# Padding rows of the routed-expert tiles: pad constant, its staging buffer, the pad scatter and the height of the output tensor

A Trainium2 kernel in raw Bass for eight cores, reviewed for correctness before it was run.

## The reference

~~~python
import numpy as np
import jax
import jax.numpy as jnp
def _softmax(x, axis=-1):
    return jax.nn.softmax(x, axis=axis)
def _gelu(x):
    return jax.nn.gelu(x, approximate=True)
def _silu(x):
    return jax.nn.silu(x)
def _sigmoid(x):
    return jax.nn.sigmoid(x)
def _layernorm(x, axis=-1, eps=1e-5):
    m = jnp.mean(x, axis=axis, keepdims=True)
    v = jnp.var(x, axis=axis, keepdims=True)
    return (x - m) / jnp.sqrt(v + eps)
def _scatter_add(tgt, idx, src, axis=0):
    return tgt.at[idx].add(src)
def _segment_sum(src, seg, n):
    return jax.ops.segment_sum(src, seg, n)
kernel_name = 'mk_seq_preln_d1_jaxref_1024_e26363'
def setup_inputs(seed: int = 0):
    np.random.seed(seed)
    _w = jnp.asarray
    def _L0_attn_setup():
        import math
        import jax, jax.numpy as jnp
        import numpy as np
        D_MODEL = 1024
        N_HEADS = 16
        HEAD_DIM = D_MODEL // N_HEADS
        B, L = (2, 2048)
        EPS = 1e-05
        def _gammas():
            return jnp.array([1.0 - 2.0 ** (-5 - math.floor(8 * i / N_HEADS)) for i in range(N_HEADS)], dtype=jnp.float32)
        def _decay_mask(seq_len):
            idx = jnp.arange(seq_len)
            diff = idx[:, None] - idx[None, :]
            g = _gammas()[:, None, None]
            pow_ = g ** jnp.maximum(diff, 0).astype(jnp.float32)
            return jnp.where(diff >= 0, pow_, 0.0)
        key = jax.random.key(seed)
        ks = jax.random.split(key, 7)
        s = 1.0 / math.sqrt(D_MODEL)
        x = jax.random.normal(ks[0], (B, L, D_MODEL), dtype=jnp.float32)
        Wq = jax.random.normal(ks[1], (N_HEADS, D_MODEL, HEAD_DIM), dtype=jnp.float32) * s
        Wk = jax.random.normal(ks[2], (N_HEADS, D_MODEL, HEAD_DIM), dtype=jnp.float32) * s
        Wv = jax.random.normal(ks[3], (N_HEADS, D_MODEL, HEAD_DIM), dtype=jnp.float32) * s
        gn_weight = jnp.ones((D_MODEL,), dtype=jnp.float32)
        gn_bias = jnp.zeros((D_MODEL,), dtype=jnp.float32)
        Wout = jax.random.normal(ks[4], (D_MODEL, D_MODEL), dtype=jnp.float32) * s
        return {'x': x, 'Wq': Wq, 'Wk': Wk, 'Wv': Wv, 'gn_weight': gn_weight, 'gn_bias': gn_bias, 'Wout': Wout}
    _L0_attn_in = _L0_attn_setup()
    def _L0_ffn_setup():
        import jax, jax.numpy as jnp
        import numpy as np
        B, S, H = (2, 4096, 1024)
        E, K, I = (8, 2, 1408)
        key = jax.random.key(seed)
        ks = jax.random.split(key, 9)
        sc = 0.02
        return {'hidden_states': jax.random.normal(ks[0], (B, S, H), jnp.float32), 'gate_w': jax.random.normal(ks[1], (E, H), jnp.float32) * sc, 'w_gate': jax.random.normal(ks[2], (E, H, I), jnp.float32) * sc, 'w_up': jax.random.normal(ks[3], (E, H, I), jnp.float32) * sc, 'w_down': jax.random.normal(ks[4], (E, I, H), jnp.float32) * sc, 'sw_gate': jax.random.normal(ks[5], (H, I), jnp.float32) * sc, 'sw_up': jax.random.normal(ks[6], (H, I), jnp.float32) * sc, 'sw_down': jax.random.normal(ks[7], (I, H), jnp.float32) * sc, 'shared_gate_w': jax.random.normal(ks[8], (1, H), jnp.float32) * sc}
    _L0_ffn_in = _L0_ffn_setup()
    _d = {
        "L0_attn_x": _L0_attn_in["x"],
        "L0_attn_Wq": _L0_attn_in["Wq"],
        "L0_attn_Wk": _L0_attn_in["Wk"],
        "L0_attn_Wv": _L0_attn_in["Wv"],
        "L0_attn_gn_weight": _L0_attn_in["gn_weight"],
        "L0_attn_gn_bias": _L0_attn_in["gn_bias"],
        "L0_attn_Wout": _L0_attn_in["Wout"],
        "L0_ffn_gate_w": _L0_ffn_in["gate_w"],
        "L0_ffn_w_gate": _L0_ffn_in["w_gate"],
        "L0_ffn_w_up": _L0_ffn_in["w_up"],
        "L0_ffn_w_down": _L0_ffn_in["w_down"],
        "L0_ffn_sw_gate": _L0_ffn_in["sw_gate"],
        "L0_ffn_sw_up": _L0_ffn_in["sw_up"],
        "L0_ffn_sw_down": _L0_ffn_in["sw_down"],
        "L0_ffn_shared_gate_w": _L0_ffn_in["shared_gate_w"],
    }
    _x0 = _d["L0_attn_x"]
    _d["L0_attn_x"] = jax.random.normal(jax.random.fold_in(jax.random.key(seed), 1), (8, 4096, 1024), dtype=_x0.dtype)
    del _x0
    return _d
def reference(L0_attn_x, L0_attn_Wq, L0_attn_Wk, L0_attn_Wv, L0_attn_gn_weight, L0_attn_gn_bias, L0_attn_Wout, L0_ffn_gate_w, L0_ffn_w_gate, L0_ffn_w_up, L0_ffn_w_down, L0_ffn_sw_gate, L0_ffn_sw_up, L0_ffn_sw_down, L0_ffn_shared_gate_w):
    def _L0_attn_ref(x, Wq, Wk, Wv, gn_weight, gn_bias, Wout):
        import math
        import jax, jax.numpy as jnp
        import numpy as np
        D_MODEL = 1024
        N_HEADS = 16
        HEAD_DIM = D_MODEL // N_HEADS
        B, L = (2, 2048)
        EPS = 1e-05
        def _gammas():
            return jnp.array([1.0 - 2.0 ** (-5 - math.floor(8 * i / N_HEADS)) for i in range(N_HEADS)], dtype=jnp.float32)
        def _decay_mask(seq_len):
            idx = jnp.arange(seq_len)
            diff = idx[:, None] - idx[None, :]
            g = _gammas()[:, None, None]
            pow_ = g ** jnp.maximum(diff, 0).astype(jnp.float32)
            return jnp.where(diff >= 0, pow_, 0.0)
        Bq, Lq, _ = x.shape
        Q = jnp.einsum('bld,hde->bhle', x, Wq)
        K = jnp.einsum('bld,hde->bhle', x, Wk)
        V = jnp.einsum('bld,hde->bhle', x, Wv)
        Dm = _decay_mask(Lq)
        scores = jnp.einsum('bhle,bhme->bhlm', Q, K) * Dm[None] / math.sqrt(HEAD_DIM)
        out = jnp.einsum('bhlm,bhme->bhle', scores, V)
        combined = out.transpose(0, 2, 1, 3).reshape(Bq, Lq, D_MODEL)
        c = combined.transpose(0, 2, 1).reshape(Bq, N_HEADS, HEAD_DIM, Lq)
        mean = jnp.mean(c, axis=(2, 3), keepdims=True)
        var = jnp.var(c, axis=(2, 3), keepdims=True)
        c = (c - mean) / jnp.sqrt(var + EPS)
        c = c.reshape(Bq, D_MODEL, Lq)
        c = c * gn_weight[None, :, None] + gn_bias[None, :, None]
        combined = c.transpose(0, 2, 1)
        return combined @ Wout
    def _L0_ffn_ref(hidden_states, gate_w, w_gate, w_up, w_down, sw_gate, sw_up, sw_down, shared_gate_w):
        import jax, jax.numpy as jnp
        import numpy as np
        B, S, H = (2, 4096, 1024)
        E, K, I = (8, 2, 1408)
        b, s, h = hidden_states.shape
        x = hidden_states.reshape(-1, h)
        logits = jnp.einsum('th,eh->te', x, gate_w)
        probs = jax.nn.softmax(logits.astype(jnp.float32), axis=-1)
        topk_w, topk_i = jax.lax.top_k(probs, K)
        topk_w = topk_w / jnp.sum(topk_w, axis=-1, keepdims=True)
        combine = jnp.sum(jax.nn.one_hot(topk_i, E, dtype=topk_w.dtype) * topk_w[..., None], axis=1)
        combine = combine.astype(x.dtype)
        g = jnp.einsum('th,ehi->eti', x, w_gate)
        u = jnp.einsum('th,ehi->eti', x, w_up)
        eo = jnp.einsum('eti,eih->eth', jax.nn.silu(g) * u, w_down)
        out = jnp.einsum('te,eth->th', combine, eo)
        sg = jax.nn.sigmoid(jnp.einsum('th,oh->to', x, shared_gate_w))
        so = jax.nn.silu(x @ sw_gate) * (x @ sw_up) @ sw_down
        out = out + sg * so
        return out.reshape(b, s, h)
    x = L0_attn_x
    x = x + _L0_attn_ref(_layernorm(x, axis=-1), L0_attn_Wq, L0_attn_Wk, L0_attn_Wv, L0_attn_gn_weight, L0_attn_gn_bias, L0_attn_Wout)
    x = x + _L0_ffn_ref(_layernorm(x, axis=-1), L0_ffn_gate_w, L0_ffn_w_gate, L0_ffn_w_up, L0_ffn_w_down, L0_ffn_sw_gate, L0_ffn_sw_up, L0_ffn_sw_down, L0_ffn_shared_gate_w)
    return x
~~~

## The kernel before

This version failed with a data race:

~~~text
RaceCondition: Single-core race (core 0)
READ(out) without proper synchronization with prior op WRITE(out) that updates r_acc to 144, but this READ only waited on r_acc >= 128. Both are SDMA packets (numbered per (queue, engine) ring, over the whole run, in the order their producers registered them): prior is packet #120 on SWDGE queue 0 (qPoolDynamic) engine 0; current is packet #121 on SWDGE queue 0 (qPoolDynamic) engine 0: same ring (engine 0), but no packet from #120 up to (not including) #121 carries DMB, and a bit on the later packet itself orders nothing before it. Remedy: DMB on the earlier packet (or one between them) if the [cut]
Prior Instruction I-18233 :  PL DMACopy out=[dt.float32@out_set:[[1024, 4224], [1, 1024]]] in=[dt.float32@r_y_set:[[2048, 128], [1, 1024]], dt.int32@r_meta_set:[[32, 128], [1, 1]], R[Pool_last_index]] queue=qPoolDynamic mode=Copy oob_is_err=True cce_op=AluOpType.add single_packet=False ant_dge_precooked=False  update:S[r_acc]+=16
Current Instruction I-18236 :  PL DMACopy out=[dt.float32@out_set:[[1024, 4224], [1, 1024]]] in=[dt.float32@r_y_set+1024:[[2048, 128], [1, 1024]], dt.int32@r_meta_set+16:[[32, 128], [1, 1]], R[Pool_last_index]] queue=qPoolDynamic mode=Copy oob_is_err=True cce_op=AluOpType.add single_packet=False ant_dge_precooked=False  update:S[r_acc]+=16
~~~

Parts that the change does not touch are left out, as marked.

~~~python
import math
import contextlib
import numpy as np
import ml_dtypes
import concourse.bass as bass
import concourse.mybir as mybir
from concourse.bass_utils import run_bass_kernel_spmd
F32 = mybir.dt.float32
BF16 = mybir.dt.bfloat16
I32 = mybir.dt.int32
U32 = mybir.dt.uint32
AF = mybir.ActivationFunctionType
ALU = mybir.AluOpType
AX = mybir.AxisListType
L, D, NH, HE = 4096, 1024, 16, 64
C = 128
SC = 512
NSC = L // SC
NCC = SC // C
IFF = 1408
NIT = IFF // 128
NTILE = L // SC
EPS = 1e-5
GNN = float(HE * L)
ENGINES = ("tensor", "vector", "scalar", "sync", "gpsimd")
ROW = D + 32
RT = 256
REG = L + RT
WSLOT = 8 * IFF
def _gammas64():
    return np.array([1.0 - 2.0 ** (-5 - math.floor(8 * i / NH)) for i in range(NH)],
                    dtype=np.float64)
class Sem:
    def __init__(self, nc, es, name):
        self.h = es.enter_context(nc.semaphore(name))
        self.n = 0
    def up(self, k=1):
        self.n += k
        return self.h, self.n
class Emitter:
    def __init__(self, nc):
        self.nc = nc
        self.q = {k: [] for k in ENGINES}
    def __call__(self, eng, fn):
        self.q[eng].append(fn)
    def flush_block(self):
        with self.nc.Block() as block:
            for name in ENGINES:
                fns = self.q[name]
                if fns:
                    getattr(block, name)(lambda e, fns=tuple(fns): [f(e) for f in fns])
        self.q = {k: [] for k in ENGINES}
def build_nc():
    nc = bass.Bass("TRN2", target_bir_lowering=False)
    x_h = nc.dram_tensor("x", [L, D], F32, kind="ExternalInput").ap()
    wq_h = nc.dram_tensor("wq", [D, D], F32, kind="ExternalInput")
    wk_h = nc.dram_tensor("wk", [D, D], F32, kind="ExternalInput")
    wv_h = nc.dram_tensor("wv", [D, D], F32, kind="ExternalInput")
    wout_h = nc.dram_tensor("wout", [D, D], F32, kind="ExternalInput")
    gate9_h = nc.dram_tensor("gate9", [D, 9], F32, kind="ExternalInput")
    wg_h = nc.dram_tensor("wg", [8, D, IFF], F32, kind="ExternalInput")
    wu_h = nc.dram_tensor("wu", [8, D, IFF], F32, kind="ExternalInput")
    wd_h = nc.dram_tensor("wd", [8, IFF, D], F32, kind="ExternalInput")
    swg_h = nc.dram_tensor("swg", [D, IFF], F32, kind="ExternalInput")
    swu_h = nc.dram_tensor("swu", [D, IFF], F32, kind="ExternalInput")
    swd_h = nc.dram_tensor("swd", [IFF, D], F32, kind="ExternalInput")
    dmask_h = nc.dram_tensor("dmask", [C, NH * C], BF16, kind="ExternalInput").ap()
    gcols_h = nc.dram_tensor("gcols", [C, 2 * NH], F32, kind="ExternalInput").ap()
    gnwb_h = nc.dram_tensor("gnwb", [C, 16], F32, kind="ExternalInput").ap()
    eye_h = nc.dram_tensor("eye", [C, C], BF16, kind="ExternalInput").ap()
    fcst_h = nc.dram_tensor("fcst", [C, 20], F32, kind="ExternalInput").ap()
    tri_h = nc.dram_tensor("tri", [C, 2 * C], BF16, kind="ExternalInput").ap()
    pad_h = nc.dram_tensor("pad", [C, ROW // 2], F32, kind="ExternalInput").ap()
    out_h = nc.dram_tensor("out", [L + C, D], F32, kind="ExternalOutput").ap()
    comb_h = nc.dram_tensor("comb", [L, D], BF16, kind="Internal").ap()
    wbf_h = nc.dram_tensor("wbf", [24, C, WSLOT], BF16, kind="Internal").ap()
    xs_h = nc.dram_tensor("xs", [8 * REG, ROW // 2], F32, kind="Internal").ap()
    g64 = _gammas64()
    gC_imm = [float(np.float32(g64[h] ** C)) for h in range(NH)]
    es = contextlib.ExitStack()
    sb = lambda name, shape, dt: es.enter_context(nc.sbuf_tensor(name, shape, dt))
    wout_bf = sb("wout_bf", [C, 8 * D], BF16)
    gate9_bf = sb("gate9_bf", [C, 8 * 9], BF16)
    s12 = sb("s12", [C, 16], F32)
    w01 = sb("w01", [C, 2 * WSLOT], BF16)
    sems = {}
    for name in ("sld", "gld", "sst", "sc1", "pet", "vct", "peq", "vcq",
                 "pea", "vca", "vst", "scst", "pgn", "vgn", "scg2", "scku", "sctb"):
        sems[name] = Sem(nc, es, name)
    S = lambda k: sems[k]
    em = Emitter(nc)
    def emit_ln_sc(src, dst, per_tt_wait=None):
        ss = S("sc1")
        def s_ln(sc):
            for tt in range(4):
                if per_tt_wait is not None:
                    w = per_tt_wait[tt]
                    sc.wait_ge(S(w[0]).h, w[1])
                if tt >= 1:
                    sc.drain()
                sc.activation(sqdump[:, :], src[:, tt * D:(tt + 1) * D], AF.Identity,
                              accum_out=cols[:, tt:tt + 1])
                sc.drain()
                sc.activation(sqdump[:, :], src[:, tt * D:(tt + 1) * D], AF.Square,
                              accum_out=cols[:, 4 + tt:5 + tt])
            sc.drain()
            sc.mul(cols[:, 8:12], cols[:, 0:4], 1.0 / D)
            sc.drain()
            for tt in range(4):
                sc.mul(cols[:, 16 + tt:17 + tt], cols[:, 8 + tt:9 + tt],
                       cols[:, 8 + tt:9 + tt])
            sc.drain()
            sc.mul(cols[:, 16:20], cols[:, 16:20], -1.0)
            sc.mul(cols[:, 20:24], cols[:, 4:8], 1.0 / D)
            sc.drain()
            for tt in range(4):
                sc.add(cols[:, 20 + tt:21 + tt], cols[:, 20 + tt:21 + tt],
                       cols[:, 16 + tt:17 + tt])
            sc.drain()
            sc.activation(cols[:, 16:20], cols[:, 20:24], AF.Ln, bias=cst[:, 0:1])
            sc.drain()
            sc.activation(cols[:, 12:16], cols[:, 16:20], AF.Exp, scale=cst[:, 1:2])
            sc.mul(cols[:, 24:28], cols[:, 8:12], -1.0)
            sc.drain()
            for tt in range(4):
                sc.mul(cols[:, 24 + tt:25 + tt], cols[:, 24 + tt:25 + tt],
                       cols[:, 12 + tt:13 + tt])
            sc.drain()
            for tt in range(4):
                ins = sc.activation(dst[:, tt * D:(tt + 1) * D],
                                    src[:, tt * D:(tt + 1) * D], AF.Identity,
                                    scale=cols[:, 12 + tt:13 + tt],
                                    bias=cols[:, 24 + tt:25 + tt])
            ins.then_inc(ss.h, 1)
        ss.n += 1
        em("scalar", s_ln)
        return ss.n
    with contextlib.ExitStack() as p1es:
        sb1 = lambda name, shape, dt: p1es.enter_context(nc.sbuf_tensor(name, shape, dt))
        ps1 = lambda name, shape, dt: p1es.enter_context(nc.psum_tensor(name, shape, dt))
        eye = sb1("eye_sb", [C, C], BF16)
        gnwb = sb1("gnwb_sb", [C, 16], F32)
# ... lines 143 to 206 left out
        em.flush_block()
        def emit_t512a(src, dst, wait_sem=None, wait_tgt=0):
            pe, vc = S("pet"), S("vct")
            for dt in range(8):
                reg = psb[:, (dt % 2) * 1024:(dt % 2) * 1024 + 512]
                def ttr(t, dt=dt, reg=reg, w=(wait_sem if dt == 0 else None),
                        wt=wait_tgt, banktgt=vc.n - 1):
                    if w is not None:
                        t.wait_ge(S(w).h, wt)
                    if banktgt >= 1:
# ... lines 217 to 266 left out
        for c in range(NSC):
# ... lines 268 to 281 left out
            em("tensor", lambda t, tgt=att_done_prev: (t.wait_ge(S("vca").h, tgt)
                                                       if tgt else None))
            emit_t512a(xln_bf, xlnT, wait_sem="sc1", wait_tgt=ln_done)
            tr_done = S("vct").n
# ... lines 286 to 290 left out
            for gidx, (kind, idx) in enumerate(groups):
                bk = bank(gidx % 2)
                def tqkv(t, kind=kind, idx=idx, bk=bk, gidx=gidx,
                         trtgt=tr_done,
                         banktgt=(evac_tgts[gidx - 2] if gidx >= 2 else None),
                         atgt=att_done_prev):
                    if gidx == 0:
                        t.wait_ge(S("vct").h, trtgt)
                        if atgt:
                            t.wait_ge(S("vca").h, atgt)
                    if banktgt is not None:
                        t.wait_ge(S(banktgt[0]).h, banktgt[1])
                    for dt in range(8):
# ... lines 304 to 574 left out
            v.tensor_copy(bcast[:, :], bank(2)[:, 0:32])
            v.drain()
            for half in range(2):
                rows = slice(half * HE, (half + 1) * HE)
                v.tensor_mul(s12[rows, 0:8], bcast[rows, 16 + half:32:2], gnwb[rows, 0:8])
            v.drain()
            for half in range(2):
                rows = slice(half * HE, (half + 1) * HE)
                v.tensor_mul(s12[rows, 8:16], bcast[rows, half:16:2], s12[rows, 0:8])
            v.drain()
            ins = v.tensor_sub(s12[:, 8:16], gnwb[:, 8:16], s12[:, 8:16])
            ins.then_inc(S("vgn").h, 1)
        S("vgn").n += 1
        em("vector", gn_v3)
        gn_done = S("vgn").n
        em.flush_block()
    with contextlib.ExitStack() as p2es:
        sb2 = lambda name, shape, dt: p2es.enter_context(nc.sbuf_tensor(name, shape, dt))
        emit_ffn(nc, es, em, sb2, dict(
            x=x_h, comb=comb_h, out=out_h, wbf=wbf_h, xs=xs_h, pad=pad_h, swd=swd_h,
            fcst=fcst_h, tri=tri_h), w01, wout_bf, gate9_bf, s12, shw, cv)
        em.flush_block()
    es.close()
    return nc
def emit_ffn(nc, es, em, sb2, dr, w01, wout_bf, gate9_bf, s12, shw, cv):
    sem = lambda name: Sem(nc, es, name)
    psum = es.enter_context(nc.psum_tensor("ffn_ps", [C, 8 * 512], F32))
    bank = lambda i: psum[:, i * 512:(i + 1) * 512]
    fcst = sb2("fcst_sb", [C, 20], F32)
    iota8 = fcst[:, 0:8]
    ebase = fcst[:, 8:16]
    ptok = fcst[:, 16:20]
    tri = sb2("tri_sb", [C, 2 * C], BF16)
    tbl = sb2("tbl", [C, 3, 8], I32)
    padp = sb2("padp", [C, 16], I32)
    w234 = sb2("w234", [C, 3 * WSLOT], BF16)
    wslot = [w01[:, 0:WSLOT], w01[:, WSLOT:2 * WSLOT]] + \
            [w234[:, i * WSLOT:(i + 1) * WSLOT] for i in range(3)]
    ld = sem("f_ld")
    wsem = [sem("f_w%d" % i) for i in range(6)]
    xl = [sem("f_x0"), sem("f_x1")]
    cl = sem("f_comb")
    tx = [sem("f_tx0"), sem("f_tx1")]
    st = [sem("f_st0"), sem("f_st1")]
    sct = sem("f_sct")
    padw = [sem("f_pad%d" % e) for e in range(8)]
    p_w, p_gu, p_dn, p_rt, p_rk = (sem("f_" + k) for k in ("pw", "pgu", "pdn", "prt", "prk"))
    v_aff, v_w, v_h, v_dn, v_nw, v_lg, v_arg, v_m, v_rk, v_pos, v_cnt, v_pad = (
        sem("f_v" + k) for k in ("aff", "w", "h", "dn", "nw", "lg", "arg", "m", "rk", "pos", "cnt", "pad"))
    a_si, a_nm, a_ex = (sem("f_a" + k) for k in ("si", "nm", "ex"))
    def wait(e, tok):
        if tok is not None and tok[1] > 0:
            e.wait_ge(tok[0], tok[1])
    t_ld = ld.up(32)
    def ld_const(s):
        s.dma_start(out=fcst[:, :], in_=dr["fcst"]).then_inc(ld.h, 16)
        s.dma_start(out=tri[:, :], in_=dr["tri"]).then_inc(ld.h, 16)
    em("sync", ld_const)
    swd_s = sem("f_swd")
    t_wd = swd_s.up(16)
    def ld_swd(g):
        g.dma_start(out=wslot[2], in_=bass.AP(dr["swd"], 0, [[D, C], [C * D, NIT], [1, D]])
                    ).then_inc(swd_s.h, 16)
    em("gpsimd", ld_swd)
    with contextlib.ExitStack() as des:
        sb3 = lambda name, shape, dt: des.enter_context(nc.sbuf_tensor(name, shape, dt))
        x1a = sb3("x1a", [C, 4 * D], F32)
        combT = sb3("combT", [C, 8, SC], BF16)
        padv = combT[:, 0:3, :].rearrange("p a b -> p (a b)")[:, 0:ROW].bitcast(F32)
        xT2a = sb3("xln2T0", [C, 8, SC], BF16)
        xrow = sb3("xrow", [C, 4, ROW], BF16)
        si = sb3("sh_si", [C, 2, SC], BF16)
        x1b = sb3("x1b", [C, 4 * D], F32)
        x1 = [x1a, x1b]
        xrowF = xrow[:, :, :].bitcast(F32)
        metaF = xrow[:, :, D:ROW].bitcast(F32)
        metaI = xrow[:, :, D:ROW].bitcast(I32)
        xT2 = [xT2a, sb3("xln2T1", [C, 8, SC], BF16)]
        h_sb = sb3("sh_h", [C, NIT, SC], BF16)
        bst = sb3("bst", [C, 4, 2, 6], F32)
        mv = sb3("mv", [C, 4, 2], F32)
        nw = sb3("nw", [C, 6, 4], F32)
        lgs = sb3("lgs", [C, 4, 9], F32)
        mx = sb3("mx", [C, 4, 8], F32)
        mi = sb3("mi", [C, 4, 8], U32)
        mif = sb3("mif", [C, 4, 2], F32)
        arg = sb3("arg", [C, 8], F32)
        ex = sb3("ex", [C, 8], F32)
        wr = sb3("wr", [C, 8], F32)
        w2 = sb3("w2", [C, 4], F32)
        oh = [sb3("oh%d" % i, [C, 4, 8], F32) for i in range(2)]
        tmp = [sb3("rtmp%d" % i, [C, 4, 8], F32) for i in range(2)]
        msk = sb3("msk", [C, 32], BF16)
        rk = sb3("rk", [C, 2, 4, 8], F32)
        base = sb3("base", [C, 5, 8], F32)
        posf = sb3("posf", [C, 8], F32)
        posi = sb3("posi", [C, 8], I32)
        tblf = sb3("tblf", [C, 16], F32)
        def v_init(v):
            v.memset(metaF, 0.0)
            wait(v, t_ld)
            v.tensor_copy(base[:, 4, :], ebase)
            v.drain()
        em("vector", v_init)
        def load_x(t):
            tok = xl[t % 2].up(64)
            def f(s):
                for tt in range(4):
                    s.dma_start(out=x1[t % 2][:, tt * D:(tt + 1) * D],
                                in_=dr["x"][t * SC + tt * C:t * SC + (tt + 1) * C, :]
                                ).then_inc(xl[t % 2].h, 16)
            em("sync", f)
            return tok
        def load_combT(t, after):
            tok = cl.up(16)
            def f(s):
                wait(s, after)
                s.dma_start_transpose(out=combT[:, :, :],
                                      in_=dr["comb"][t * SC:(t + 1) * SC, :]).then_inc(cl.h, 16)
            em("sync", f)
            return tok
        def load_pad(after):
            def f(s):
                wait(s, after)
                s.dma_start(out=padv, in_=dr["pad"]).then_inc(ld.h, 16)
            em("sync", f)
            return ld.up(16)
        def affine(t, loaded):
            def f(v):
                wait(v, loaded)
                for dt in range(8):
                    i = v.tensor_scalar(combT[:, dt, :], combT[:, dt, :], s12[:, dt:dt + 1],
                                        s12[:, 8 + dt:9 + dt], ALU.mult, ALU.add)
                i.then_inc(v_aff.h, 1)
            em("vector", f)
            return v_aff.up()
        wbank_free = [None, None]
        def wout(t, ready, x_loaded):
            toks = []
            for g in range(8):
                tl, dc = g // 2, g % 2
                free = wbank_free[g % 2]
                def pe(q, g=g, tl=tl, dc=dc, free=free):
                    if g == 0:
                        wait(q, ready)
                    wait(q, free)
                    for dt in range(8):
                        i = q.matmul(bank(g % 2), combT[:, dt, tl * C:(tl + 1) * C],
                                     wout_bf[:, dt * D + dc * 512:dt * D + (dc + 1) * 512],
                                     start=(dt == 0), stop=(dt == 7))
                    i.then_inc(p_w.h, 1)
                em("tensor", pe)
                done = p_w.up()
                def ve(v, g=g, tl=tl, dc=dc, done=done):
                    if g == 0:
                        wait(v, x_loaded)
                    wait(v, done)
                    xs_ = x1[t % 2][:, tl * D + dc * 512:tl * D + (dc + 1) * 512]
                    v.tensor_add(xs_, xs_, bank(g % 2)).then_inc(v_w.h, 1)
                    v.drain()
                    v.bn_stats(bst[:, tl, dc, :], xs_)
                    if dc == 1:
                        v.drain()
                        v.bn_aggr(mv[:, tl, :], bst[:, tl, :, :])
                em("vector", ve)
                wbank_free[g % 2] = v_w.up()
            last_pe = (p_w.h, p_w.n)
            def newton(v):
                v.drain()
                ve_, sh, y, a, b, nb = (nw[:, k, :] for k in range(6))
                v.tensor_scalar_add(ve_, mv[:, :, 1], EPS)
                v.drain()
                v.tensor_scalar(sh.bitcast(I32), ve_.bitcast(I32), 1, None, ALU.logical_shift_right)
                v.drain()
                v.tensor_scalar(y.bitcast(I32), sh.bitcast(I32), -1.0, float(0x5f3759df),
                                ALU.mult, ALU.add)
                v.drain()
                for _ in range(3):
                    v.scalar_tensor_tensor(a, y, -0.5, y, ALU.mult, ALU.mult)
                    v.drain()
                    v.tensor_tensor(b, a, ve_, ALU.mult)
                    v.drain()
                    v.scalar_tensor_tensor(y, b, 1.5, y, ALU.add, ALU.mult)
                    v.drain()
                v.scalar_tensor_tensor(nb, mv[:, :, 0], -1.0, y, ALU.mult,
                                       ALU.mult).then_inc(v_nw.h, 1)
            em("vector", newton)
            return last_pe, v_nw.up()
        def norm(t, rstd, rows_free):
            toks = []
            for tl in range(4):
                def f(a, tl=tl):
                    if tl == 0:
# ... lines 768 to 782 left out
        def router_logits(t, xt_ready):
# ... lines 784 to 798 left out
            def v1(v):
# ... lines 800 to 807 left out
                v.tensor_sub(arg[:, 0:4], mx[:, :, 1], mx[:, :, 0])
                v.tensor_scalar(arg[:, 4:8], lgs[:, :, 8], -1.0, None, ALU.mult).then_inc(v_arg.h, 1)
                for b in range(4):
                    v.max_index(mi[:, b, :], mx[:, b, :], lgs[:, b, 0:8])
# ... lines 812 to 852 left out
        def router_rank_v(t, done):
            t_rk, t_pos = v_rk.up(), v_pos.up()
            t_cnt = v_cnt.up() if t == NTILE - 1 else None
            if t_cnt is not None:
                v_pad.up()
            def v2(v):
# ... lines 859 to 874 left out
                v.tensor_copy(posi[:, :], posf[:, :]).then_inc(v_pos.h, 1)
                if t_cnt is not None:
                    v.tensor_tensor(tblf[:, 0:16].rearrange("p (e b) -> p e b", b=2),
                                    base[:, 4, :].unsqueeze(2).to_broadcast([C, 8, 2]),
# ... lines 879 to 881 left out
                    v.tensor_copy(padp[:, :], tblf[:, 0:16]).then_inc(v_pad.h, 1)
                    v.tensor_scalar_add(tbl[:, 0, :], rk[:, 1, 0, :], float(RT - 1))
                    v.drain()
                    v.tensor_scalar(tbl[:, 1, :], tbl[:, 0, :], 8, None, ALU.logical_shift_right)
                    v.drain()
                    v.tensor_scalar(rk[:, 1, 0, :], tbl[:, 1, :], 1.0, None, ALU.max)
                    v.drain()
                    v.scalar_tensor_tensor(rk[:, 1, 1, :], rk[:, 1, 0, :], float(RT), ebase,
                                           ALU.mult, ALU.add)
                    v.reduce_sum(rk[:, 1, 2, 0:1], rk[:, 1, 0, :], axis=AX.X)
# ... lines 892 to 899 left out
            def gs(g):
                wait(g, t_pos)
                for b in range(4):
                    for k in range(2):
                        g.indirect_dma_start(
                            out=dr["xs"],
                            out_offset=bass.IndirectOffsetOnAxis(
                                ap=posi[:, k * 4 + b:k * 4 + b + 1], axis=0),
                            in_=xrowF[:, b, :], in_offset=None).then_inc(sct.h, 16)
            em("gpsimd", gs)
            return t_sct, t_cnt
        h_hist = [None, None]
        def gate_up(t, xt_ready, after_it):
            for it in range(NIT):
# ... lines 914 to 937 left out
                if it in after_it:
                    after_it[it]()
        dn_free = [None, None]
        def down(t):
            h_done = h_hist[-1]
# ... lines 943 to 971 left out
        def store(t, store_toks):
            def f(s):
                for tl in range(4):
                    wait(s, store_toks[tl])
                    s.dma_start(out=dr["out"][t * SC + tl * C:t * SC + (tl + 1) * C, :],
                                in_=x1[t % 2][:, tl * D:(tl + 1) * D]).then_inc(st[t % 2].h, 16)
            em("sync", f)
        x_tok = {0: load_x(0)}
        comb_tok = load_combT(0, None)
        x_tok[1] = load_x(1)
        wtok = {}
        def load_w(eng, slot, piece, ap, waits):
            tok = wsem[slot].up(16)
            def f(q):
                for w_ in waits:
                    wait(q, w_)
                q.dma_start(out=ap, in_=dr["wbf"][piece]).then_inc(wsem[slot].h, 16)
            em(eng, f)
            return tok
        wtok[(0, 0)] = load_w("sync", 3, 0, wslot[3], [cv[0]])
        wtok[(0, 1)] = load_w("sync", 4, 1, wslot[4], [])
        aff = affine(0, comb_tok)
        wpe, rstd = wout(0, aff, x_tok[0])
        xt_tok = {0: norm(0, rstd, None)}
        t_m = router_logits(0, xt_tok[0])
        sct_tok = {}
        st_tok = {}
        for t in range(NTILE):
            nxt = t + 1 < NTILE
            st8 = {}
            if nxt:
                comb_tok = load_combT(t + 1, wpe)
            else:
                pad_tok = load_pad(wpe)
            def rank_pe():
                st8["rk"] = router_rank_pe(t, t_m)
            def rank_v():
                sct_tok[t], st8["cnt"] = router_rank_v(t, st8["rk"])
            def aff_next():
                if nxt:
                    st8["aff"] = affine(t + 1, comb_tok)
            gate_up(t, xt_tok[t], {1: rank_pe, 3: rank_v, 6: aff_next})
            if nxt:
                wpe, rstd = wout(t + 1, st8["aff"], x_tok[t + 1])
                xt_tok[t + 1] = norm(t + 1, rstd, sct_tok[t])
            st_tok[t], store_toks = down(t)
            if nxt:
                t_m = router_logits(t + 1, xt_tok[t + 1])
            store(t, store_toks)
            if t + 2 < NTILE:
                em("sync", lambda s, tok=st_tok[t]: wait(s, tok))
                x_tok[t + 2] = load_x(t + 2)
        cnt_tok = st8["cnt"]
        pad = padv
        dn_done = (v_dn.h, v_dn.n)
        wout_done = wpe
    w5t = sb2("w5", [C, WSLOT], BF16)
    wslot = wslot + [w5t[:, :]]
    xT = sb2("r_xT", [C, 8, RT], BF16)
    h = sb2("r_h", [C, NIT, RT], BF16)
    rsi = sb2("r_si", [C, 4, RT], BF16)
    ysb = sb2("r_y", [C, 2, D], F32)
    meta_f = sb2("r_meta", [C, 2, (ROW - D) // 2], F32)
    meta_i = meta_f[:, :, :].bitcast(I32)
    r_xfull, r_xfree, r_gu, r_si, r_h, r_y, r_yfull, r_yfree, r_mfull, r_mfree, r_acc = (
        es.enter_context(nc.semaphore("r_" + k)) for k in
        ("xfull", "xfree", "gu", "si", "h", "y", "yfull", "yfree", "mfull", "mfree", "acc"))
    take = lambda q, s_, k=1: q.wait_ge(s_, k).then_inc(s_, -k)
    t_pad = [padw[e].up(32) for e in range(8)]
    out_stored = [(st[i].h, st[i].n) for i in range(2)]
    def expert_tiles(q):
        n = q.alloc_register("n_tiles")
        for e in range(8):
            q.reg_load(n, tbl[0:1, 0, e:e + 1])
            yield e, n
    wtok[(0, 2)] = load_w("sync", 5, 2, wslot[5], [st_tok[NTILE - 2], wout_done] + t_pad)
    def pool_pads(g):
        wait(g, pad_tok)
        wait(g, (v_pad.h, v_pad.n))
        for e in range(8):
            for k in range(2):
                g.indirect_dma_start(
                    out=dr["xs"],
                    out_offset=bass.IndirectOffsetOnAxis(ap=padp[:, 2 * e + k:2 * e + k + 1], axis=0),
                    in_=pad, in_offset=None).then_inc(padw[e].h, 16)
    em("gpsimd", pool_pads)
    def sp_routed(s):
        wait(s, cnt_tok)
        ends = [s.alloc_register("end%d" % e) for e in range(8)]
        total, row = s.alloc_register("total"), s.alloc_register("row")
        for e in range(8):
            s.reg_load(ends[e], tbl[0:1, 1, e:e + 1])
        s.reg_load(total, tbl[0:1, 2, 0:1])
        s.reg_mov(row, 0)
        wait(s, sct_tok[NTILE - 1])
        for e in range(8):
            wait(s, t_pad[e])
        with s.Fori(0, total, 1):
            r = s.snap(row, min_val=0, max_val=8 * REG - RT)
            take(s, r_xfree)
            s.dma_start_transpose(out=xT[:, :, :], in_=dr["xs"].bitcast(BF16)[bass.ds(r, RT), 0:D]
                                  ).then_inc(r_xfull, 16)
            take(s, r_mfree)
            s.dma_start(out=meta_f[:, :, :], in_=dr["xs"][bass.ds(r, RT), D // 2:ROW // 2].rearrange(
                "(b p) c -> p b c", p=C)).then_inc(r_mfull, 16)
            s.reg_add(row, row, RT)
            for e in range(7):
                with s.If_eq(row, ends[e]):
                    s.reg_mov(row, (e + 1) * REG)
    em("sync", sp_routed)
    def act_weights(a, e):
        if e == 1:
            wait(a, dn_done)
        wait(a, cv[e])
        for k in range(3):
            sl = 3 * ((e + 1) % 2) + k
            a.dma_start(out=wslot[sl], in_=dr["wbf"][3 * e + k]).then_inc(wsem[sl].h, 16)
    for e in range(1, 8):
        for k in range(3):
            wtok[(e, k)] = wsem[3 * ((e + 1) % 2) + k].up(16)
    def act_routed(a):
        wait(a, cnt_tok)
        a.sem_inc(r_yfree, 1)
        act_weights(a, 1)
        for e, n in expert_tiles(a):
            with a.Fori(0, n, 1):
                for it in range(NIT):
                    take(a, r_gu)
                    a.activation(rsi[:, it % 4, :], bank(2 + it % 4)[:, 0:RT],
                                 AF.Silu).then_inc(r_si, 1)
                take(a, r_mfull, 16)
                take(a, r_yfree)
                for hf in range(2):
                    for dc in range(2):
                        take(a, r_y)
                        a.activation(ysb[:, hf, dc * 512:(dc + 1) * 512],
                                     bank((0, 1, 6, 7)[hf * 2 + dc]), AF.Copy,
                                     scale=meta_f[:, hf, 1 + e:2 + e])
                    a.drain().then_inc(r_yfull, 1)
            if e + 2 < 8:
                act_weights(a, e + 2)
    em("scalar", act_routed)
    def dve_routed(v):
        wait(v, cnt_tok)
        for e, n in expert_tiles(v):
            with v.Fori(0, n, 1):
                for it in range(NIT):
                    take(v, r_si)
                    v.tensor_mul(h[:, it, :], rsi[:, it % 4, :],
                                 bank(2 + it % 4)[:, RT:2 * RT]).then_inc(r_h, 1)
    em("vector", dve_routed)
    def pool_routed(g):
        wait(g, cnt_tok)
# ... lines 1125 to 1127 left out
        total = g.alloc_register("total")
        g.reg_load(total, tbl[0:1, 2, 0:1])
        for i in range(L * 2 // RT + 8):
            with g.If_ne(total, 0):
                for hf in range(2):
                    take(g, r_yfull)
                    g.indirect_dma_start(
                        out=dr["out"],
                        out_offset=bass.IndirectOffsetOnAxis(ap=meta_i[:, hf, 0:1], axis=0),
                        in_=ysb[:, hf, :], in_offset=None, compute_op=ALU.add).then_inc(r_acc, 16)
                g.wait_ge(r_acc, 32 * (i + 1)).then_inc(r_yfree, 1)
                g.sem_inc(r_mfree, 1)
                g.reg_sub(total, total, 1)
    em("gpsimd", pool_routed)
    v_dn_last = dn_done
    def pe_routed(q):
        wait(q, cnt_tok)
        wait(q, v_dn_last)
        q.sem_inc(r_xfree, 1)
        for e, n in expert_tiles(q):
            sl = 3 * ((e + 1) % 2)
            for k in range(2):
                wait(q, wtok[(e, k)])
            wg, wu, wd = wslot[sl], wslot[sl + 1], wslot[sl + 2]
            with q.Fori(0, n, 1):
                take(q, r_xfull, 16)
                for it in range(NIT):
                    if it >= 4:
                        take(q, r_h)
                    for w_, c0 in ((wg, 0), (wu, RT)):
                        for dt in range(8):
                            i = q.matmul(bank(2 + it % 4)[:, c0:c0 + RT],
                                         w_[:, dt * IFF + it * C:dt * IFF + (it + 1) * C],
                                         xT[:, dt, :], start=(dt == 0), stop=(dt == 7))
                    i.then_inc(r_gu, 1)
                wait(q, wtok[(e, 2)])
                for hf in range(2):
                    for dc in range(2):
                        for it in range(NIT):
                            if hf == 0 and dc == 0 and it >= 7:
                                take(q, r_h)
                            i = q.matmul(bank((0, 1, 6, 7)[hf * 2 + dc]),
                                         h[:, it, hf * C:(hf + 1) * C],
                                         wd[:, it * D + dc * 512:it * D + (dc + 1) * 512],
                                         start=(it == 0), stop=(it == NIT - 1))
                            if hf == 0 and dc == 0 and it == 0:
                                i.then_inc(r_xfree, 1)
                        i.then_inc(r_y, 1)
    em("tensor", pe_routed)
def _make_consts():
    g64 = _gammas64()
    iota = np.arange(C, dtype=np.float64)
    diff = iota[:, None] - iota[None, :]
    dmask = np.zeros((C, NH * C), dtype=np.float32)
    gcols = np.zeros((C, 2 * NH), dtype=np.float32)
    for h in range(NH):
        g = g64[h]
        Dm = np.where(diff >= 0, g ** np.maximum(diff, 0) / 8.0, 0.0)
        dmask[:, h * C:(h + 1) * C] = Dm.T.astype(np.float32)
        gcols[:, h] = (g ** iota / 8.0).astype(np.float32)
        gcols[:, NH + h] = (g ** (C - iota)).astype(np.float32)
    eye = np.eye(C, dtype=ml_dtypes.bfloat16)
    fcst = np.zeros((C, 20), dtype=np.float32)
    fcst[:, 0:8] = np.arange(8)
    fcst[:, 8:16] = np.arange(8) * REG
    fcst[:, 16:20] = np.arange(4)[None, :] * C + np.arange(C)[:, None]
    tri = np.ones((C, 2 * C), dtype=np.float32)
    tri[:, 0:C] = np.triu(tri[:, 0:C], 1)
    pad = np.zeros((C, ROW // 2), dtype=np.float32)
    pad.view(np.int32)[:, D // 2] = L + np.arange(C)
    return dict(dmask=dmask.astype(ml_dtypes.bfloat16), gcols=gcols, eye=eye, fcst=fcst,
                tri=tri.astype(ml_dtypes.bfloat16), pad=pad)
def kernel(**inputs):
    f32 = lambda k: np.ascontiguousarray(np.asarray(inputs[k], dtype=np.float32))
    x = f32("L0_attn_x")
    wq = np.ascontiguousarray(np.transpose(f32("L0_attn_Wq"), (1, 0, 2)).reshape(D, D))
    wk = np.ascontiguousarray(np.transpose(f32("L0_attn_Wk"), (1, 0, 2)).reshape(D, D))
    wv = np.ascontiguousarray(np.transpose(f32("L0_attn_Wv"), (1, 0, 2)).reshape(D, D))
    wout = f32("L0_attn_Wout")
    gate9 = np.ascontiguousarray(np.concatenate(
        [f32("L0_ffn_gate_w").T, f32("L0_ffn_shared_gate_w").T], axis=1))
    gnw = f32("L0_attn_gn_weight").reshape(8, C).T
    gnb = f32("L0_attn_gn_bias").reshape(8, C).T
    gnwb = np.ascontiguousarray(np.concatenate([gnw, gnb], axis=1))
    nc = build_nc()
    shared = dict(wq=wq, wk=wk, wv=wv, wout=wout, gate9=gate9, gnwb=gnwb,
                  wg=f32("L0_ffn_w_gate"), wu=f32("L0_ffn_w_up"), wd=f32("L0_ffn_w_down"),
                  swg=f32("L0_ffn_sw_gate"), swu=f32("L0_ffn_sw_up"),
                  swd=f32("L0_ffn_sw_down"),
                  **_make_consts())
    in_maps = [dict(shared, x=np.ascontiguousarray(x[b])) for b in range(8)]
    res = run_bass_kernel_spmd(nc, in_maps, core_ids=list(range(8)))
    return np.stack([np.asarray(r["out"], dtype=np.float32)[:L] for r in res.results], axis=0)
~~~

## The change

Each expert's token list is padded to a whole 256-row tile, and the two 128-row halves of a tile are scatter-added into `out` by two DMAs that may be in flight together. The change gives the padding `RT` = 256 different dummy rows instead of 128, so no two rows of a tile name the same row of `out`. The pad constant becomes `[RT, ROW // 2]` and is staged as two 128-row blocks side by side in the retired `combT` buffer. Block `k` is scattered for the k-th half of the pad, and `out` grows to `L + RT` rows, of which the host still returns the first `L`.

~~~diff
--- before.py
+++ after.py
@@ -69,10 +69,10 @@
     gnwb_h = nc.dram_tensor("gnwb", [C, 16], F32, kind="ExternalInput").ap()
     eye_h = nc.dram_tensor("eye", [C, C], BF16, kind="ExternalInput").ap()
     fcst_h = nc.dram_tensor("fcst", [C, 20], F32, kind="ExternalInput").ap()
     tri_h = nc.dram_tensor("tri", [C, 2 * C], BF16, kind="ExternalInput").ap()
-    pad_h = nc.dram_tensor("pad", [C, ROW // 2], F32, kind="ExternalInput").ap()
-    out_h = nc.dram_tensor("out", [L + C, D], F32, kind="ExternalOutput").ap()
+    pad_h = nc.dram_tensor("pad", [RT, ROW // 2], F32, kind="ExternalInput").ap()
+    out_h = nc.dram_tensor("out", [L + RT, D], F32, kind="ExternalOutput").ap()
     comb_h = nc.dram_tensor("comb", [L, D], BF16, kind="Internal").ap()
     wbf_h = nc.dram_tensor("wbf", [24, C, WSLOT], BF16, kind="Internal").ap()
     xs_h = nc.dram_tensor("xs", [8 * REG, ROW // 2], F32, kind="Internal").ap()
     g64 = _gammas64()
@@ -639,9 +639,9 @@
     with contextlib.ExitStack() as des:
         sb3 = lambda name, shape, dt: des.enter_context(nc.sbuf_tensor(name, shape, dt))
         x1a = sb3("x1a", [C, 4 * D], F32)
         combT = sb3("combT", [C, 8, SC], BF16)
-        padv = combT[:, 0:3, :].rearrange("p a b -> p (a b)")[:, 0:ROW].bitcast(F32)
+        padv = combT[:, 0:5, :].rearrange("p a b -> p (a b)")[:, 0:2 * ROW].bitcast(F32)
         xT2a = sb3("xln2T0", [C, 8, SC], BF16)
         xrow = sb3("xrow", [C, 4, ROW], BF16)
         si = sb3("sh_si", [C, 2, SC], BF16)
         x1b = sb3("x1b", [C, 4 * D], F32)
@@ -695,9 +695,10 @@
             return tok
         def load_pad(after):
             def f(s):
                 wait(s, after)
-                s.dma_start(out=padv, in_=dr["pad"]).then_inc(ld.h, 16)
+                s.dma_start(out=padv.rearrange("p (k c) -> p k c", k=2),
+                            in_=dr["pad"].rearrange("(k p) c -> p k c", p=C)).then_inc(ld.h, 16)
             em("sync", f)
             return ld.up(16)
         def affine(t, loaded):
             def f(v):
@@ -1052,9 +1053,9 @@
             for k in range(2):
                 g.indirect_dma_start(
                     out=dr["xs"],
                     out_offset=bass.IndirectOffsetOnAxis(ap=padp[:, 2 * e + k:2 * e + k + 1], axis=0),
-                    in_=pad, in_offset=None).then_inc(padw[e].h, 16)
+                    in_=pad[:, k * ROW // 2:(k + 1) * ROW // 2], in_offset=None).then_inc(padw[e].h, 16)
     em("gpsimd", pool_pads)
     def sp_routed(s):
         wait(s, cnt_tok)
         ends = [s.alloc_register("end%d" % e) for e in range(8)]
@@ -1192,10 +1193,10 @@
     fcst[:, 8:16] = np.arange(8) * REG
     fcst[:, 16:20] = np.arange(4)[None, :] * C + np.arange(C)[:, None]
     tri = np.ones((C, 2 * C), dtype=np.float32)
     tri[:, 0:C] = np.triu(tri[:, 0:C], 1)
-    pad = np.zeros((C, ROW // 2), dtype=np.float32)
-    pad.view(np.int32)[:, D // 2] = L + np.arange(C)
+    pad = np.zeros((RT, ROW // 2), dtype=np.float32)
+    pad.view(np.int32)[:, D // 2] = L + np.arange(RT)
     return dict(dmask=dmask.astype(ml_dtypes.bfloat16), gcols=gcols, eye=eye, fcst=fcst,
                 tri=tri.astype(ml_dtypes.bfloat16), pad=pad)
 def kernel(**inputs):
     f32 = lambda k: np.ascontiguousarray(np.asarray(inputs[k], dtype=np.float32))
~~~

## The check

The check is the build for the chip, then a run in the instruction-level simulator with its race detector on. The run must end, and the outputs must be finite and agree with the reference within bounds. The ways it can end:

A. it passes
B. a data race: two accesses to the same memory (SBUF, PSUM or DRAM) that nothing orders, a PSUM bank conflict among them
C. a semaphore race: a wait that different increments can meet, or an increment or clear that is not ordered with a wait and can change what the wait sees
D. deadlock or hang: instructions wait on each other for ever, whether the build finds the cycle, the simulator stops, or the run times out
E. NaN or inf turns up in an output or on the way
F. wrong values: finite, but they differ from the reference by more than the check allows
G. a read of memory that was never written or still holds another tile's data, or an access out of bounds
H. the build refuses the kernel: no space, an operand or instruction that the hardware rules do not allow, or a check of the builder such as low-precision accumulation
I. the chip stops the program with an error

## The review, before the run

**The reported race, replayed.** The message says the earlier DMA raises `r_acc` to 144 while the later one had waited for 128. Since 128 = 32·4, this is trip `i = 4`, half 0 against half 1. Trips 0 to 3 issue the same unordered pair and were not reported, so the detector compares the rows really addressed and not the whole `out` pattern.

The old token was `L + p` for both pad blocks. Two pad rows 128 apart therefore named one row of `out`, which happens when an expert's last tile has fewer than 128 real rows.

The Trainium skill's page "DMA: Bandwidth & Descriptors" says that two DMAs on one engine are not ordered and that overlapping accumulates lose additions. Disjoint rows, or a completion wait, are therefore required.

**Are the rows disjoint now?** The pad row from block `k`, partition `p` carries `L + 128k + p`, so the 256 values are distinct. `padp[:, 2e+k]` places 256 rows after the expert's count, and a tile holds a subset of those plus real tokens. A token occurs once per expert, and a tile belongs to one expert. Half 0 and half 1 are then disjoint, and indices within each DMA are unique. The left-out offset arithmetic does not matter for distinctness as long as it maps each pad row to its own slot.

**Across trips.** Different experts reuse dummy rows `L..L+255`. `g.wait_ge(r_acc, 32 * (i + 1))` needs both DMAs of trip `i`, 16 increments each, before trip `i+1` issues. No partial count can satisfy it.

**Staging buffer.** `combT[:, 0:5, :]` is 2560 bf16, of which 2·1056 = 2112 are taken, giving 1056 fp32. The split into `[128, 2, 528]` matches the source view of `[256, 528]`. The slices `k*ROW//2:(k+1)*ROW//2` are 0:528 and 528:1056. `load_pad` waits for `wpe`, the last `wout` matmul that reads `combT`. No later `load_combT` exists at `t = 7`.

**Reuse after `des` closes.** This place was the most doubtful, because `pad` outlives its tensor. Per partition, and assuming freed space is handed out again from the same base, `x1a` takes 0..16384 and `combT` 16384..24576. The pad now covers 16384..20608 instead of ending at 18496. `w5` takes 0..22528, so it contains the whole pad, and its load waits on `[st_tok[NTILE - 2], wout_done] + t_pad`. `xT` starts at 22528, beyond the pad, and SP also waits on every `t_pad`. The wider pad reaches no unguarded tensor.

**Counts.** `ld` goes 32 then 48, still with one pad DMA. Each `padw[e]` gets two DMAs, and 32 is awaited. Pool waits for `pad_tok` and `v_pad` before reading. No count changes.

**Bounds.** The largest token is 4096 + 255 < 4352 rows of `out`. The largest pad position in a region is 4096 + 255 < `REG` = 4352. The host array and `pad_h` are both `[256, 528]`, and the return still slices `[:L]`.

**Routed pipeline, unchanged.**
- PE takes `r_h` 7 + 4 = 11 times for `NIT` = 11.
- ACT takes four `r_y` before the next tile's Silu, which protects `h` and banks 0, 1, 6 and 7.
- `act_weights(a, e + 2)` follows the last `r_y` of expert `e`, so PE has finished with that slot group.
- Forty Pool trips cover 8192/256 + 8.

**Least trusted.** Rows `L..L+255` of `out` are written by no visible `store`, and the accumulate reads them. They may hold NaN, but pad products land only there and the host drops them. Nothing reads them into a real token. The pad rows of `xs` are zero with zero weights. The remaining risk is a check of the raw tensor, or a later fault that the earlier stop at trip 4 hid, such as an expert switch or the final numerics.

Chances: A 77%, B 6%, C 2%, D 2%, E 4%, F 4%, G 3%, H 1%, I 1%.

Forecast: A

## The result

The version passed the check. It also gave the right result on a Trainium2 chip.

## Why

**What the earlier run pins down.** The version before the change failed on one pair of accumulating DMAs. The later one waited for `r_acc >= 128`, which is 32·4, and the earlier one raised it to 144, which is 32·4 + 16. With `g.wait_ge(r_acc, 32 * (i + 1))` that is the `i = 4` trip of `pool_routed`, half 0 against half 1.

The version after the change still issues both halves of a trip with no wait on `r_acc` between them (the `take(g, r_yfull)` there does not wait for the first DMA), and it passes. So the cure is not an ordering; it is that the two halves no longer name a common row of `out`.

**Why the rows collided before.** Both pad blocks carried tokens `L + p`. In an expert's last tile with r real rows, two pad rows 128 apart both exist when r is below 128, and both held the same token. Half 0 and half 1 then each added into that row. On overlapping accumulates, the Trainium skill's page "DMA: Bandwidth & Descriptors" says that additions can be lost.

**Why they are disjoint now.** `pad.view(np.int32)[:, D // 2] = L + np.arange(RT)` gives 256 different tokens. `"(k p) c -> p k c"` puts row 128k + p in block k, partition p. `in_=pad[:, k * ROW // 2:(k + 1) * ROW // 2]` sends columns 0:528 for k = 0 and 528:1056 for k = 1. The pad rows of one tile are a subset of 256 distinct rows, and a real token occurs once in a tile.

Had the scatter kept `in_=pad` narrowed to its first block for both k, the old tokens would have been written twice again. The order of the blocks matters less: any one-to-one placement of the 256 rows stays distinct.

**Across trips.** Other experts use the same dummy rows. The wait for `32 * (i + 1)` demands all 16 increments of both DMAs before the next trip issues. With a smaller target, a pad row of one trip could still be in flight when the next trip adds to it.

**Size of `out`.** The largest token is 4096 + 255 = 4351, inside `[L + RT, D]` = 4352 rows. With the old 4224 rows, the second block would have left the tensor, and the printed instruction has `oob_is_err=True`.

**The staging buffer.** `combT[:, 0:5, :]` holds 2560 elements per partition and 2·1056 = 2112 are needed. The old `0:3` held 1536, too few. The load waits for `wpe`, the last `wout` matmul that reads `combT`, and no later `load_combT` exists in the last tile.

The buffer is still read after its tensor has closed. `w5` may then lie over it, so its load waits on `[st_tok[NTILE - 2], wout_done] + t_pad`. Dropping `t_pad` there could let weights overwrite pad rows that a scatter is still reading.

**Counts.** `ld` goes from 32 to 48 as before with one pad DMA. Each `padw[e]` still receives two DMAs for the 32 awaited.

**Not settled.** No visible line writes rows `L` to `L + 255` of `out`, yet the accumulate reads them. The pass shows that this does no harm to the check, and the host returns only `[:L]`; it does not show what those rows hold. The computation of `padp` is partly left out. A run with only some of the five edits was not run.

## On a chip

A simulator pass shows no row conflict for the routing of these inputs; other routings were not run, but the 256 distinct tokens do not depend on the routing (from the code). That overlapping accumulates lose additions on trn2 rests on the Trainium skill's page "DMA: Bandwidth & Descriptors", and this version also gave the right result on a chip. What the chip holds in the dummy rows of `out` before the first accumulate rests on nothing shown.

## The review in hindsight

The forecast A was right. The deciding step was replaying the message as "trip `i = 4`, half 0 against half 1" and tying it to "The old token was `L + p` for both pad blocks", then showing that the new tokens are distinct and that the wait on `r_acc` still separates trips.

The review inferred from the silence on trips 0 to 3 that the detector compares the rows really addressed. The passing run supports that, since the same unordered pair remains.

The comparison of addresses after `des` closes rests on an assumed allocation order, and the review says so. The conclusion does not hang on it for `w5` and `xT`, because the loads into both wait for the pad scatters. The worry about unwritten rows in `out` was marked as the least trusted place and did not come true. No real flaw decided anything.

## What to carry to other kernels

When two accumulating DMAs may be in flight together, list the rows each one names, padding rows included; either the rows are disjoint or a full completion wait must stand between them. Dummy targets need as many distinct rows as can be in flight at once, not as many as one DMA has. When the padding grows, follow it through everything sized by it: the constant, the staging slice, the column offsets of the scatter and the height of the target. A pass with the pair still unordered shows that disjoint rows were enough for this check on these inputs.
